# A change to a kernel

A Trainium2 kernel in raw Bass. Each change is traced through the code before it is run; then its result is given, and at the end why.

## The inputs

From the reference program:

~~~python
kernel_name = 'mk_seq_preln_d2_jaxref_r8_cf7c97'
~~~

The reference program's inputs, by name, type and shape:

~~~text
L0_attn_hidden_states: float32 [1, 1024, 512]
L0_attn_in_proj_w: float32 [10304, 512]
L0_attn_conv_weight: float32 [6144, 4]
L0_attn_conv_bias: float32 [6144]
L0_attn_dt_bias: float32 [64]
L0_attn_A_log: float32 [64]
L0_attn_D: float32 [64]
L0_attn_norm_weight: float32 [4096]
L0_attn_out_proj_w: float32 [512, 4096]
L0_ffn_gate_qweight: int32 [64, 1376]
L0_ffn_gate_scales: float32 [4, 1376]
L0_ffn_gate_qzeros: int32 [4, 172]
L0_ffn_gate_g_idx: int32 [512]
L0_ffn_up_qweight: int32 [64, 1376]
L0_ffn_up_scales: float32 [4, 1376]
L0_ffn_up_qzeros: int32 [4, 172]
L0_ffn_up_g_idx: int32 [512]
L0_ffn_down_qweight: int32 [172, 512]
L0_ffn_down_scales: float32 [10, 512]
L0_ffn_down_qzeros: int32 [10, 64]
L0_ffn_down_g_idx: int32 [1376]
L1_attn_Wq: float32 [512, 16, 32]
L1_attn_bq: float32 [16, 32]
L1_attn_Wk: float32 [512, 16, 8]
L1_attn_bk: float32 [16, 8]
L1_attn_Wv: float32 [512, 16, 8]
L1_attn_bv: float32 [16, 8]
L1_ffn_W_base: float32 [512, 512]
L1_ffn_b_base: float32 [512]
L1_ffn_W_router: float32 [8, 512]
L1_ffn_A: float32 [8, 16, 512]
L1_ffn_B: float32 [8, 512, 16]
~~~

## The kernel

This version passes the check below. Parts that the changes do not touch are left out, as marked.

~~~python
from contextlib import ExitStack
import numpy as np
import concourse.bass as bass
from concourse import mybir
F32 = mybir.dt.float32
F32R = mybir.dt.float32r
BF16 = mybir.dt.bfloat16
I32 = mybir.dt.int32
U32 = mybir.dt.uint32
ALU = mybir.AluOpType
ACT = mybir.ActivationFunctionType
AX = mybir.AxisListType
P = 128
L = 1024
D = 512
KT = D // P
HALF = L // 2
NC = L // P
CH = NC // 2
H = 64
HD = 64
G = 8
HG = H // G
GW = HG * HD
NS = 128
TAPS = 4
# ... lines 27 to 32 stand in the diff
NTHR = 63
KD = PART + PART * HG + NTHR
MASK = -32768.0
def wait(eng, sem, count):
    if isinstance(count, int) and count <= 0:
        return
    eng.wait_ge(sem, count)
def at(eng, value):
    return value if isinstance(value, int) else eng.snap(value)
def three_pass(pe, out, lhs, rhs, k_tiles):
    last = None
    for k in range(k_tiles):
        (lh, ll), (rh, rl) = lhs(k), rhs(k)
        for n, (a, b) in enumerate(((lh, rh), (lh, rl), (ll, rh))):
            last = pe.matmul(out, a, b, start=(k == 0 and n == 0), stop=(k == k_tiles - 1 and n == 2))
    return last
def mixer(nc, io, ctx, x_res, ident):
    def sb(name, shape, dt=F32):
        return ctx.enter_context(nc.sbuf_tensor(name, shape, dt))
    def pb(name):
        return ctx.enter_context(nc.psum_tensor(name, [P, 512], F32))
    def sem(name):
# ... lines 55 to 61 stand in the diff
    norm_w = sb("norm_scale", [P, G, GW // P])
    pre = sb("pre", [P, 2, HALF + TAPS - 1])
    halo = sb("halo", [P, TILES, TAPS - 1])
    conv = sb("conv", [P, 2, HALF])
    conv_th = sb("conv_th", [P, 2, HALF])
    xbc = sb("xbc", [P, TILES, L])
    d_lhs = sb("decay_lhs", [KD, 2, P], BF16)
    d_rhs = sb("decay_rhs", [KD, 2, HG * P], BF16)
    em = sb("em", [P, 2, HG * P])
    gm = sb("gm", [P, P])
    b_tok = sb("b_tok", [P, P])
    xs = sb("xs", [P, 2, GW])
    x_dt = sb("x_dt", [P, GW])
    x_w = sb("x_w", [P, GW])
    x_d = sb("x_d", [P, GW])
    y = sb("y", [P, 2, GW])
    gate_th = sb("gate_th", [P, GW])
    gate = sb("gate", [P, GW])
    z = sb("z", [P, GW])
    zt_hi = sb("zt_hi", [P, GW // P, P], F32R)
    zt_lo = sb("zt_lo", [P, GW // P, P], F32R)
    junk = sb("junk", [P, GW])
    state = sb("state", [P, GW])
    state_dec = sb("state_dec", [P, GW])
    dt_t = sb("dt_t", [P, NC, H])
    dtw_t = sb("dtw_t", [P, NC, H])
    ecum_t = sb("ecum_t", [P, NC, H])
    etot_t = sb("etot_t", [P, NC, H])
    head_g = sb("head_g", [P, 4, NC, HG])
    d_g = sb("d_g", [P, HG])
    tri = sb("tri_mask", [P, P])
    d_b = sb("d_b", [P, H])
    head_c = sb("head_consts", [P, 4])
    stats = sb("stats", [P, NC, 6])
    mean_var = sb("mean_var", [P, NC, 2])
    rstd = sb("rstd", [P, NC])
    m_half = sb("m_half", [P, 1])
    ss = sb("ss", [P, 2])
    ssv = sb("ssv", [P, 2])
    g_rstd = sb("g_rstd", [P, 2])
    xnt = xs
    p_tile, p_gate, p_d0, p_d1 = pb("p_tile"), pb("p_gate"), pb("p_d0"), pb("p_d1")
    p_x, p_in, p_y, p_gb = pb("p_x"), pb("p_in"), pb("p_y"), pb("p_gb")
    parts = nc.dram_tensor("cum_parts", [G, PART, HG, L], BF16, kind="Internal").ap()
    w_rows = io["w"].rearrange("n p c -> (n p) c")
# ... lines 107 to 118 stand in the diff
        sem(f"act_{k}") for k in ("xs", "e", "cin", "th", "tg", "zhi", "ss", "whi"))
    s_head = sem("ve_head")
    s_gm, s_m, s_halo, s_tap, s_xc, s_sg, s_zlo, s_res, s_t, s_y, s_z, s_stu, s_v, s_wloo = (
        sem(f"ve_{k}") for k in ("gm", "m", "halo", "tap", "xc", "sg", "zlo", "res", "t", "y", "z",
                                 "stu", "v", "wloo"))
    s_xdt, s_xw, s_xd, s_std, s_txd, s_rs, s_wlo = (
        sem(f"pool_{k}") for k in ("xdt", "xw", "xd", "std", "txd", "rs", "wlo"))
    MADE_IN = [(0, 1), (2, 3), (4,), (5,)]
    SPLIT_IN = {1: (0, 1), 2: (2, 3), 3: (4,), 4: (5,), 7: (6, 7, 8, 9)}
    LAST = NC * G - 1
    def half_cols(hf):
        return slice(hf * HALF, (hf + 1) * HALF)
    def conv_tiles(g, last, c):
        def made(c):
            if last and c >= CH:
                return []
            half = 2 * g + c // CH + 1
            return [(half * TILES + j, g + c // CH, j, 1 - c // CH) for j in MADE_IN[c % CH]]
        return (made(c - 1)[1:] if c % CH else []), made(c)
    def heads(k, c):
        return head_g[:, k, c, :].unsqueeze(2).broadcast_to([P, HG, HD])
# ... lines 140 to 157 stand in the diff
        for c in range(NC):
            sp.dma_start(x_res[:, c, :], io["x"][c * P:(c + 1) * P, :]).then_inc(s_x[c], 16)
            if c == 1:
                sp.dma_start(ident[:], io["ident"]).then_inc(s_const, 16)
                sp.dma_start(head_c[:, 0:2], io["head_c"]).then_inc(s_const, 16)
                sp.dma_start(z[:], io["w_dt"]).then_inc(s_const, 16)
        sp.dma_start(conv_w[:], io["conv_w"]).then_inc(s_const, 16)
        sp.dma_start(norm_w[:], io["norm_w"]).then_inc(s_const, 16)
        sp.dma_start(tri[:], io["tri"]).then_inc(s_const, 16)
        sp.dma_start(d_b[:], io["d"].broadcast_to([P, H])).then_inc(s_const, 16)
        for i in range(2):
            sp.dma_start(d_lhs[:, i, :], io["d_lhs"]).then_inc(s_dconst, 16)
# ... lines 170 to 183 stand in the diff
            wait(sp, s_d, n - 1)
            cs = slice(c * P, (c + 1) * P)
            sp.dma_start(d_lhs[PART:PART + PART * HG, c % 2, :],
                         parts.rearrange("g k h t -> (g k h) t")[bass.ds(lhs_row, PART * HG), cs])\
                .then_inc(s_dl[c % 2], 16)
            sp.dma_start(d_rhs[0:PART, c % 2, :].rearrange("k (h t) -> k h t", h=HG),
                         parts.rearrange("g k h t -> (g k) h t")[bass.ds(rhs_row, PART), :, cs])\
# ... lines 191 to 202 stand in the diff
        def group(g, last):
            for c in range(NC):
                if c + 2 < NC:
                    load_d(g, c + 2)
# ... lines 207 to 213 stand in the diff
                load_w(g, w)
        out_weights(0)
        group(0, False)
        with sp.Fori(1, G - 1) as g:
            out_weights(g)
            group(g, False)
        out_weights(G - 1)
        group(G - 1, True)
    @block.gpsimd
    def _(pool):
        def group(g, last):
            for c in range(NC):
                n = g * NC + c
                st = g * (NC - 1) + c
                if c > 0:
                    pool.wait_ge(s_stu, n)
                    pool.tensor_tensor(by_head(state_dec[:]), by_head(state[:]), heads(ETOT, c), ALU.mult)\
# ... lines 231 to 238 left out
                pool.tensor_tensor(by_head(x_dt[:]), by_head(xs[:, c % 2, :]), heads(DT, c), ALU.mult)\
# ... lines 240 to 243 left out
                pool.tensor_tensor(by_head(x_d[:]), by_head(xs[:, c % 2, :]),
                                   d_g[:].unsqueeze(2).broadcast_to([P, HG, HD]), ALU.mult)\
                    .then_inc(s_xd, 1)
                splits = () if last else SPLIT_IN.get(c, ())
                for w in splits[:2]:
                    w_rest(g + 1, w)
                if c > 0:
                    pool.wait_ge(s_t, st)
                    pool.wait_ge(s_xd, n + 1)
                    pool.tensor_tensor(y[:, c % 2, :], y[:, c % 2, :], x_d[:], ALU.add).then_inc(s_txd, 1)
                for w in splits[2:]:
                    w_rest(g + 1, w)
        def norm(m, slot):
            pool.wait_ge(s_v, m + 1)
            pool.tensor_tensor(g_rstd[:, slot:slot + 1], ssv[:, slot:slot + 1], m_half[:], ALU.pow).then_inc(s_rs, 1)
# ... lines 259 to 275 stand in the diff
        group(G - 1, True)
        norm(LAST, (NC - 1) % 2)
    @block.scalar
# ... lines 279 to 297 stand in the diff
            act.activation(conv_th[:, j % 2, :], conv[:, j % 2, :], ACT.Tanh).then_inc(s_th, 1)
        def z_round(m):
            act.wait_ge(s_zt, m + 1)
            act.activation(zt_hi[:].rearrange("p k t -> p (k t)"), p_in[:], ACT.Copy).then_inc(s_zhi, 1)
        def gate_tanh(m):
            act.wait_ge(s_gate, m + 1)
            wait(act, s_sg, m)
            act.activation(gate_th[:], p_gate[:], ACT.Tanh, scale=0.5).then_inc(s_tg, 1)
        def group(g, last):
            for c in range(NC):
                n = g * NC + c
                first = isinstance(g, int) and n == 0
                left, made = conv_tiles(g, last, c)
                splits = () if last else SPLIT_IN.get(c, ())
                for T, tg, j, _ in left:
                    tile_in(T, tg, j)
                act.wait_ge(s_xt, n + 1)
                wait(act, s_xd, n - 1)
                act.activation(xs[:, c % 2, :], p_x[:], ACT.Copy).then_inc(s_xs, 1)
                if not first:
# ... lines 318 to 320 left out
                for k, p in enumerate((p_d0, p_d1)):
                    act.activation(em[:, c % 2, k * 512:(k + 1) * 512], p[:], ACT.Exp).then_inc(s_e, 1)
# ... lines 323 to 328 left out
                for T, tg, j, _ in made[:1]:
                    tile_in(T, tg, j)
                    if not left:
                        tile_tanh(T, j)
                if c == 0:
                    wait(act, s_out, n)
                    w_round(g, TILES + KT)
                    w_round(g, TILES + KT + 1)
                for w in splits[2:]:
                    w_round(g + 1, w)
                act.wait_ge(s_y, n + 1)
                wait(act, s_ss, n)
                wait(act, s_v, n - 1)
                act.activation(junk[:], y[:, c % 2, :], ACT.Square, accum_out=ss[:, c % 2:c % 2 + 1])\
                    .then_inc(s_ss, 1)
                if left:
                    for T, tg, j, _ in made[:1]:
                        tile_tanh(T, j)
                if not (last and c == NC - 1):
                    gate_tanh(n + 1)
# ... lines 349 to 382 stand in the diff
            group(g, False)
        group(G - 1, True)
        z_round(LAST)
    @block.vector
    def _(ve):
        def first_taps(T, g, j, hf):
            s = j % 2
            wait(ve, s_tap, TAPS * (T - 1))
            if hf == 0:
                ve.memset(pre[:, s, 0:TAPS - 1], 0.0).then_inc(s_halo, 1)
            else:
                ve.tensor_copy(pre[:, s, 0:TAPS - 1], halo[:, j, :]).then_inc(s_halo, 1)
            ve.wait_ge(s_cin, 2 * (T + 1))
            ve.wait_ge(s_halo, T + 1)
            for k in range(TAPS - 2):
                tap(T, g, j, k)
        def tap(T, g, j, k):
            s = j % 2
            wait(ve, s_tap, TAPS * T + k)
            ve.scalar_tensor_tensor(out=conv[:, s, :], in0=pre[:, s, k:k + HALF],
                                    scalar=conv_w[:, bass.ds(g, 1), j, k],
                                    in1=conv[:, s, :], op0=ALU.mult, op1=ALU.add).then_inc(s_tap, 1)
        def last_tap(T, g, j, hf):
            tap(T, g, j, TAPS - 2)
            ve.tensor_copy(halo[:, j, :], pre[:, j % 2, HALF:HALF + TAPS - 1]).then_inc(s_tap, 1)
        def silu(T, g, j, hf):
            ve.wait_ge(s_th, T + 1)
            ve.scalar_tensor_tensor(out=xbc[:, j, half_cols(hf)], in0=conv_th[:, j % 2, :], scalar=1.0,
                                    in1=conv[:, j % 2, :], op0=ALU.add, op1=ALU.mult).then_inc(s_xc, 1)
        def variance(m, slot):
            ve.wait_ge(s_ss, m + 1)
            wait(ve, s_rs, m - 1)
            ve.tensor_scalar(ssv[:, slot:slot + 1], ss[:, slot:slot + 1], 1.0 / GW, EPS, ALU.mult, ALU.add)\
                .then_inc(s_v, 1)
        def z_rest(m):
            ve.wait_ge(s_zhi, m + 1)
            ve.tensor_tensor(zt_lo[:].rearrange("p k t -> p (k t)"), p_in[:],
                             zt_hi[:].rearrange("p k t -> p (k t)").bitcast(F32), ALU.subtract).then_inc(s_zlo, 1)
        def residual(m, c):
            ve.wait_ge(s_out, m + 1)
            ve.wait_ge(s_rs, m + 1)
            wait(ve, s_res, m)
            ve.scalar_tensor_tensor(out=x_res[:, c, :], in0=p_y[:], scalar=g_rstd[:, c % 2:c % 2 + 1],
                                    in1=x_res[:, c, :], op0=ALU.mult, op1=ALU.add).then_inc(s_res, 1)
        def gate_silu(m):
            ve.wait_ge(s_tg, m + 1)
            wait(ve, s_z, m)
            ve.scalar_tensor_tensor(out=gate[:], in0=gate_th[:], scalar=1.0, in1=p_gate[:],
                                    op0=ALU.add, op1=ALU.mult).then_inc(s_sg, 1)
# ... lines 432 to 438 stand in the diff
            wait(ve, s_xd, g * NC)
            wait(ve, s_t, g * (NC - 1))
            for k, a in enumerate((dt_t, dtw_t, ecum_t, etot_t)):
                ve.tensor_scalar(head_g[:, k, :, :], a[:, :, bass.ds(g * HG, HG)], 1.0, None, ALU.mult)\
                    .then_inc(s_head, 1)
            ve.tensor_scalar(d_g[:], d_b[:, bass.ds(g * HG, HG)], 1.0, None, ALU.mult).then_inc(s_head, 1)
            for c in range(NC):
                n = g * NC + c
                st = g * (NC - 1) + c
                first = isinstance(g, int) and n == 0
                left, made = conv_tiles(g, last, c)
                made = made[:1]
                if not first:
# ... lines 452 to 455 left out
                ve.tensor_tensor(gm[:], p_gb[:, 0:P], tri[:], ALU.mult).then_inc(s_gm, 1)
                ve.tensor_copy(b_tok[:], p_gb[:, P:2 * P]).then_inc(s_gm, 1)
                if not first:
# ... lines 459 to 487 left out
                if c > 0:
                    ve.wait_ge(s_std, st)
                    ve.tensor_tensor(state[:], p_x[:], state_dec[:], ALU.add).then_inc(s_stu, 1)
# ... lines 491 to 501 left out
                if c > 0:
                    ve.wait_ge(s_txd, st)
                    ve.tensor_tensor(y[:, c % 2, :], y[:, c % 2, :], p_y[:], ALU.add).then_inc(s_y, 1)
                else:
# ... lines 506 to 508 left out
                    ve.tensor_tensor(y[:, c % 2, :], x_d[:], p_y[:], ALU.add).then_inc(s_y, 1)
                ve.wait_ge(s_y, n + 1)
                ve.wait_ge(s_sg, n + 1)
                wait(ve, s_zt, n)
                ve.tensor_tensor(z[:], y[:, c % 2, :], gate[:], ALU.mult).then_inc(s_z, 1)
                if left:
                    for tile in made:
                        last_tap(*tile)
                        silu(*tile)
                if not (last and c == NC - 1):
                    gate_silu(n + 1)
# ... lines 520 to 555 stand in the diff
        ve.tensor_scalar(t_dt, t_w, -1.0, None, ALU.add).then_inc(dt_ve, 1)
        ve.reciprocal(t_rem, t_w).then_inc(dt_ve, 1)
        ve.wait_ge(dt_ve, 7)
        ve.tensor_tensor(t_dt, t_e, t_dt, ALU.subtract).then_inc(dt_ve, 1)
        ve.wait_ge(dt_ve, 8)
        ve.tensor_tensor(t_dt, t_dt, t_rem, ALU.mult).then_inc(dt_ve, 1)
        ve.wait_ge(dt_ve, 9)
        ve.wait_ge(dt_ac, 4)
        ve.tensor_tensor(t_dt, t_dt, t_r, ALU.add).then_inc(dt_ve, 1)
        ve.tensor_scalar(t_v, t_v, 0.0, None, ALU.max).then_inc(dt_ve, 1)
# ... lines 566 to 598 stand in the diff
            group(g, False)
        group(G - 1, True)
        variance(LAST, (NC - 1) % 2)
        z_rest(LAST)
# ... lines 603 to 614 stand in the diff
            pe.wait_ge(s_z, m + 1)
            for k in range(GW // P):
                mm = pe.transpose(p_in[:, k * P:(k + 1) * P], z[:, k * P:(k + 1) * P], ident[:])
            mm.then_inc(s_zt, 1)
        def gate_product(m, c):
            wait(pe, s_sg, m)
# ... lines 621 to 626 stand in the diff
                       lambda k: (w_hi[:, TILES + KT + k, :], w_lo[:, TILES + KT + k, :]), GW // P).then_inc(s_out, 1)
        def group(g, last):
            for c in range(NC):
                n = g * NC + c
                first = isinstance(g, int) and n == 0
                left, made = conv_tiles(g, last, c)
                cs = slice(c * P, (c + 1) * P)
                if c % CH == 0:
                    pe.wait_ge(s_xc, (2 * g + c // CH + 1) * TILES)
                wait(pe, s_stu, n)
# ... lines 637 to 642 stand in the diff
                pe.wait_ge(s_dl[c % 2], 32 * (g * (NC // 2) + c // 2 + 1))
                wait(pe, s_e, 2 * n)
                for k, p in enumerate((p_d0, p_d1)):
# ... lines 646 to 655 stand in the diff
                if not first:
                    out_product(n - 1)
                if c > 0:
                    pe.wait_ge(s_stu, n)
                    pe.wait_ge(s_zlo, n)
                    pe.matmul(p_in[:], xbc[:, TC, cs], state[:], start=True, stop=True).then_inc(s_inter, 1)
                pe.wait_ge(s_gm, 2 * (n + 1))
                pe.wait_ge(s_xw, n + 1)
                pe.wait_ge(s_xs, n + 1)
                pe.matmul(p_x[:], b_tok[:], x_w[:], start=True, stop=True).then_inc(s_stn, 1)
                pe.wait_ge(s_m, 2 * (n + 1))
                pe.wait_ge(s_xdt, n + 1)
                wait(pe, s_res, n)
                for h in range(HG):
# ... lines 670 to 681 stand in the diff
        for c in range(NC):
            pe.wait_ge(ln_xn, c + 1)
            wait(pe, ln_lo, c - 1)
# ... lines 685 to 707 stand in the diff
        group(0, False)
        with pe.Fori(1, G - 1) as g:
            group(g, False)
        group(G - 1, True)
        z_transpose(LAST)
        out_product(LAST)
INTER = 1376
# ... lines 715 to 719 left out
def swiglu_up(nc, io, ctx, x_res, h, wd_hi, wd_lo, ident):
    def sb(name, shape, dt=F32):
        return ctx.enter_context(nc.sbuf_tensor(name, shape, dt))
    def pb(name):
        return ctx.enter_context(nc.psum_tensor(name, [P, 512], F32))
    def sem(name):
        return ctx.enter_context(nc.semaphore(name))
# ... lines 727 to 732 left out
    w_hi = sb("f_w_hi", [P, 2, 512], F32R)
    w_lo = sb("f_w_lo", [P, 2, 512], F32R)
    g_th = sb("g_th", [P, 2, HALF])
    g_act = sb("g_act", [P, 2, HALF])
    rows = sb("f_rows", [P, 2, D])
# ... lines 738 to 750 left out
    stats = sb("f_stats", [P, NC, 6])
    mean_var = sb("f_mean_var", [P, NC, 2])
    rstd = sb("f_rstd", [P, NC])
    m_half = sb("f_m_half", [P, 1])
# ... lines 755 to 764 left out
    f_zero = sem("f_zero")
    f_small, f_gi, f_sc, f_sc2, f_zp, f_split = (sem(f"f_{k}") for k in ("small", "gi", "sc", "sc2", "zp", "split"))
    ln_st, ln_var, ln_rs, ln_xn, ln_tr, ln_hi, ln_lo = (sem(f"fln_{k}") for k in "abcdefg")
    s_q = [sem(f"f_q{m}") for m in range(3)]
    s_dq, s_g, s_u = (sem(f"f_pe_{k}") for k in ("dq", "g", "u"))
    s_unp, s_wz, s_wf, s_ga, s_h = (sem(f"f_ve_{k}") for k in ("unp", "wz", "wf", "ga", "h"))
    s_hi, s_th, s_lo, s_lod = sem("f_act_hi"), sem("f_act_th"), sem("f_pool_lo"), sem("f_ve_lod")
# ... lines 772 to 788 left out
    def _(sp):
        def load_q(t, m):
            row = at(sp, (3 * t + m) * P)
            wait(sp, s_unp, 3 * t + m - 2)
            sp.dma_start(q[:, m, :], q_rows[bass.ds(row, P), :]).then_inc(s_q[m], 16)
# ... lines 794 to 799 left out
        sp.dma_start(gi_gu, io["gi_gu"].broadcast_to([PART * GU, 2 * D])).then_inc(f_gi, 16)
        sp.dma_start(gi_d0, io["gi_d"][:, 0:L].broadcast_to([PART * GD, L])).then_inc(f_gi, 16)
        sp.dma_start(gi_d1, io["gi_d"][:, L:NI].broadcast_to([PART * GD, NI - L])).then_inc(f_gi, 16)
# ... lines 803 to 808 left out
        sp.wait_ge(f_sc, 32 * PART)
# ... lines 810 to 812 left out
        sp.dma_start(sc_d[0:PART * GD, :], sd_dram.rearrange("k p n -> (k p n)").rearrange("(r n) -> r n", n=D)).then_inc(f_sc2, 16)
# ... lines 814 to 819 left out
    def _(pool):
# ... lines 821 to 824 left out
        pool.memset(m_half[:], -0.5).then_inc(ln_rs, 1)
        for a in (sc_d, zp_d, hot_d):
            pool.memset(a[:], 0.0).then_inc(f_zero, 1)
        pool.wait_ge(ln_var, NC + 1)
        pool.wait_ge(ln_rs, 1)
        pool.tensor_tensor(rstd[:], rstd[:], m_half[:].broadcast_to([P, NC]), ALU.pow).then_inc(ln_rs, 1)
# ... lines 831 to 838 left out
    def _(act):
        def round_w(t, m, slot):
# ... lines 841 to 844 left out
            act.activation(dest(wd_hi, w_hi, t, m), wf[:, slot, :], ACT.Copy).then_inc(s_hi, 1)
        def tanh(t, hf):
            act.wait_ge(s_g, 2 * t + hf + 1)
            wait(act, s_ga, 2 * t + hf - 1)
            act.activation(g_th[:, hf, :], p_g[hf][:], ACT.Tanh, scale=0.5).then_inc(s_th, 1)
        for c in range(NC):
            act.wait_ge(ln_tr, c + 1)
            act.activation(xn_hi[:, :, c * P:(c + 1) * P], p_g[c % 2][:].rearrange("p (k t) -> p k t", k=KT),
                           ACT.Copy).then_inc(ln_hi, 1)
# ... lines 854 to 864 left out
    def _(ve):
        def dequant(t, m, slot):
# ... lines 867 to 874 left out
            ve.tensor_tensor(wz[:, slot, :], q4[:, slot, :], p_z[slot][:], ALU.subtract).then_inc(s_wz, 1)
# ... lines 876 to 880 left out
            ve.tensor_tensor(wf[:, slot, :], wz[:, slot, :], p_s[slot][:], ALU.mult).then_inc(s_wf, 1)
        ve.wait_ge(f_small, 96)
        src = sc_raw
        for k in range(PART):
            wait(ve, f_split, 2 * k)
            ve.tensor_copy(sc_part[k][:], src[:]).then_inc(f_split, 1)
            if k < PART - 1:
                ve.wait_ge(f_split, 2 * k + 1)
                ve.tensor_tensor(sc_rest[:], src[:], sc_part[k][:], ALU.subtract).then_inc(f_split, 1)
            src = sc_rest
# ... lines 891 to 893 left out
        for gi, hot, groups, col in ((gi_gu, hot_gu[:], GU, 0), (gi_d0, hot_d[0:PART * GD, 0:L], GD, 1),
# ... lines 895 to 897 left out
            ve.tensor_scalar(below, gi, 0.0, float(groups), ALU.is_lt, ALU.mult).then_inc(f_zp, 1)
            ve.wait_ge(f_zp, n + 1)
            ve.tensor_tensor(below, below, gi, ALU.add).then_inc(f_zp, 1)
# ... lines 901 to 914 left out
        for c in range(NC):
            ve.bn_stats(stats[:, c, :], x_res[:, c, :]).then_inc(ln_st, 1)
        for c in range(NC):
            ve.wait_ge(ln_st, c + 1)
            ve.bn_aggr(mean_var[:, c, :], stats[:, c, :]).then_inc(ln_var, 1)
        ve.wait_ge(ln_var, NC)
        ve.tensor_scalar(rstd[:], mean_var[:, :, 1], EPS, None, ALU.add).then_inc(ln_var, 1)
        ve.wait_ge(ln_rs, 2)
        def ln_rest(c):
            ve.wait_ge(ln_hi, c + 1)
            ve.tensor_tensor(xn_lo[:, :, c * P:(c + 1) * P], p_g[c % 2][:].rearrange("p (k t) -> p k t", k=KT),
                             xn_hi[:, :, c * P:(c + 1) * P].bitcast(F32), ALU.subtract).then_inc(ln_lo, 1)
        for c in range(NC):
            wait(ve, ln_tr, c - 1)
            ve.tensor_scalar(rows[:, c % 2, :], x_res[:, c, :], mean_var[:, c, 0:1], rstd[:, c:c + 1],
                             ALU.subtract, ALU.mult).then_inc(ln_xn, 1)
# ... lines 931 to 935 left out
        def gate(t, hf):
            ve.wait_ge(s_th, 2 * t + hf + 1)
            wait(ve, s_h, 2 * t + hf - 1)
            ve.scalar_tensor_tensor(out=g_act[:, hf, :], in0=g_th[:, hf, :], scalar=1.0, in1=p_g[hf][:],
                                    op0=ALU.add, op1=ALU.mult).then_inc(s_ga, 1)
        def down_rest(t, slot):
            ve.wait_ge(s_hi, 3 * t + 3)
            ve.tensor_tensor(wd_lo[:, bass.ds(t, 1), :].rearrange("p a n -> p (a n)"), wf[:, slot, :],
                             dest(wd_hi, w_hi, t, 2).bitcast(F32), ALU.subtract).then_inc(s_lod, 1)
        def inner(t, hf):
            ve.wait_ge(s_u, 2 * t + hf + 1)
            ve.wait_ge(s_ga, 2 * t + hf + 1)
            ve.scalar_tensor_tensor(out=h[:, bass.ds(t, 1), half_of(hf)].rearrange("p a t -> p (a t)"),
                                    in0=g_act[:, hf, :], scalar=0.5, in1=p_u[hf][:],
                                    op0=ALU.mult, op1=ALU.mult).then_inc(s_h, 1)
# ... lines 951 to 963 left out
    def _(pe):
        def spread(t, m, slot):
# ... lines 966 to 976 left out
            for k in range(KT):
                r = slice(m * D + k * P, m * D + (k + 1) * P)
                mm = pe.matmul(p_s[slot][:, k * P:(k + 1) * P], hot_gu[:, r], sc_gu[:, cols], start=True, stop=True)
            mm.then_inc(s_dq, 1)
        def product(t, m, hf):
            p, done = ((p_g, s_g), (p_u, s_u))[m]
            wait(pe, (s_ga, s_h)[m], 2 * t + hf - 1)
            if hf == 0:
                pe.wait_ge(s_lo, 2 * t + m + 1)
            three_pass(pe, p[hf][:],
                       lambda k: (w_hi[:, m, k * P:(k + 1) * P], w_lo[:, m, k * P:(k + 1) * P]),
                       lambda k: (xn_hi[:, k, half_of(hf)], xn_lo[:, k, half_of(hf)]), KT).then_inc(done, 1)
        for c in range(NC):
            pe.wait_ge(ln_xn, c + 1)
            wait(pe, ln_lo, c - 1)
            for k in range(KT):
                mm = pe.transpose(p_g[c % 2][:, k * P:(k + 1) * P], rows[:, c % 2, k * P:(k + 1) * P], ident[:])
# ... lines 994 to 1024 left out
def token_tiles(nc, io, ctx, x_res, h, wd_hi, wd_lo, ident):
    def sb(name, shape, dt=F32):
        return ctx.enter_context(nc.sbuf_tensor(name, shape, dt))
    def pb(name):
        return ctx.enter_context(nc.psum_tensor(name, [P, 512], F32))
    def sem(name):
        return ctx.enter_context(nc.semaphore(name))
# ... lines 1032 to 1055 left out
    m_half = sb("t_m_half", [P, 1])
# ... lines 1057 to 1070 left out
        sem(f"t_ve_{k}") for k in ("add", "ln2", "n2", "lo2", "qkv", "m1", "s", "den", "att", "x3", "ln3",
                                   "n3", "lo3", "rt", "hw", "lo4", "fin"))
# ... lines 1073 to 1289 left out
    def _(pe):
        def step(i):
            b, c, d = i - 1, i - 2, i - 3
            if live(b):
                pe.wait_ge(v_n2, b + 1)
                wait(pe, v_lo2, b)
                for k in range(KT):
                    mm = pe.transpose(p_t2[:, k * P:(k + 1) * P], rows2[:, k * P:(k + 1) * P], ident[:])
# ... lines 1298 to 1307 left out
            if live(c):
                pe.wait_ge(v_n3, c + 1)
                wait(pe, v_lo3, c)
                for k in range(KT):
                    mm = pe.transpose(p_t3[:, k * P:(k + 1) * P], rows3[:, k * P:(k + 1) * P], ident[:])
                mm.then_inc(s_t3, 1)
            if live(d):
                pe.wait_ge(v_lo4, d + 1)
                for n, (x, w) in enumerate(((hw_hi, wl_hi), (hw_hi, wl_lo), (hw_lo, wl_hi))):
                    mm = pe.matmul(p_c[:], x[:], w[:], start=False, stop=(n == 2))
# ... lines 1318 to 1325 left out
            if live(c):
# ... lines 1327 to 1333 left out
                for k in range(KT):
                    for n, (x, w) in enumerate(((n3_hi, wb_hi), (n3_hi, wb_lo), (n3_lo, wb_hi))):
                        mm = pe.matmul(p_c[:], x[:, k, :], w[:, k, :], start=(k == 0 and n == 0), stop=False)
                mm.then_inc(s_c, 1)
        pipeline(step)
def program(nc, io, stages=4):
    with ExitStack() as outer:
        def sb(ctx, name, shape, dt=F32):
            return ctx.enter_context(nc.sbuf_tensor(name, shape, dt))
        x_res = sb(outer, "x_res", [P, NC, D])
        ident = sb(outer, "identity", [P, P])
# ... lines 1345 to 1430 left out
~~~

## The check

Each version is built for the chip and then run in the instruction-level simulator with its race detector on. The run must end, and the outputs must be finite and agree with the reference within bounds. A version can fail by a data race, a semaphore race, a deadlock, NaN or inf, wrong values, a read of memory that it has not written, or a refusal by the build. The simulator fills memory that was never written with NaN and refuses most reads of bytes that still belong to an earlier tile. The race detector takes semaphore waits and drains, with what follows from them, as order. Queue order serves between TensorE's matmuls and transposes, except in the row-tile case below; on another engine it does not order a compute instruction's write after an earlier compute instruction's read, whatever the distance. It also counts as data races, when nothing orders them, two engines on one PSUM bank and 32-partition quadrant, reads included; two matmuls from different row tiles of one tiling mode into one bank and quadrant; and two Pool instructions in which different Q7 cores both read or both write the same 16 partitions, the cores being counted from each operand's start partition. A wait on an engine's compute instruction covers its earlier compute instructions. Most reads of SBUF or PSUM bytes last written under another tensor's name are refused, padding included.

## Change 1, to the kernel above

~~~diff
--- before.py
+++ after.py
@@ -27,6 +27,7 @@
 TILES = GW // P + 2
 TB, TC = TILES - 2, TILES - 1
 WT = TILES + KT + GW // P
+RAW = 4
 EPS = 1e-5
 LOG_FLOOR = -87.0
 PART = 3
@@ -55,7 +56,7 @@
         return ctx.enter_context(nc.semaphore(name))
     xn_hi = sb("xn_hi", [P, KT, L], F32R)
     xn_lo = sb("xn_lo", [P, KT, L], F32R)
-    w_raw = sb("w_raw", [P, 2, 512])
+    w_raw = sb("w_raw", [P, RAW, 512])
     w_hi = sb("w_hi", [P, WT, 512], F32R)
     w_lo = sb("w_lo", [P, WT, 512], F32R)
     conv_w = sb("conv_taps", [P, G, TILES, TAPS + 1])
@@ -107,12 +108,13 @@
     s_x = [sem(f"s_x{i}") for i in range(NC)]
     s_const = sem("s_const")
     s_halved = sem("s_halved")
-    s_raw = [sem("s_raw0"), sem("s_raw1")]
+    s_raw = [sem(f"s_raw{i}") for i in range(RAW)]
     s_dl = [sem("s_dl0"), sem("s_dl1")]
     s_parts = sem("s_parts")
     s_dconst = sem("s_dconst")
     ln_st, ln_var, ln_rs, ln_xn, ln_tr, ln_hi, ln_lo = (sem(f"ln_{k}") for k in "abcdefg")
     dt_mm, dt_ve, dt_ac, dt_tp = (sem(f"dt_{k}") for k in ("mm", "ve", "ac", "tp"))
+    s_split_dt = sem("s_split_dt")
     s_xt, s_gb, s_d, s_prj, s_gate, s_zt, s_out, s_inter, s_intra, s_stn = (
         sem(f"pe_{k}") for k in ("xt", "gb", "d", "prj", "gate", "zt", "out", "inter", "intra", "stn"))
     s_xs, s_e, s_cin, s_th, s_tg, s_zhi, s_ss, s_whi = (
@@ -140,18 +142,11 @@
     DT, DTW, ECUM, ETOT = range(4)
     def by_head(ap):
         return ap.rearrange("p (h d) -> p h d", h=HG)
-    def rows(ap):
-        return ap.rearrange("p (a t) -> p a t", a=2)
-    t_v = xbc[0:H, 0:2, HALF:L]
-    t_a = xbc[0:H, 2:4, HALF:L]
-    t_dt = xbc[0:H, 4:6, HALF:L]
-    t_e = rows(em[0:H, 0, :])
-    t_cum = rows(em[0:H, 1, :])
-    t_w = y[0:H, :, :]
-    t_r = pre[0:H, :, 0:HALF]
-    t_rem = conv[0:H, :, :]
-    t_parts = [rows(x[0:H, 0:GW].bitcast(BF16)) for x in (x_dt, x_w, x_d)]
-    t_mask = rows(junk[0:H, :].bitcast(BF16))
+    t_v, t_a, t_dt, t_r, t_rem = (xbc[:, j, HALF:L] for j in range(5))
+    t_e, t_cum = em[:, 0, 0:HALF], em[:, 1, 0:HALF]
+    t_w = y[:, 0, :]
+    t_parts = [x[:, 0:GW // 2].bitcast(BF16) for x in (x_dt, x_w, x_d)]
+    t_mask = junk[:, 0:GW // 2].bitcast(BF16)
     block = ctx.enter_context(nc.Block())
     @block.sync
     def _(sp):
@@ -170,14 +165,13 @@
             sp.dma_start(d_rhs[:, i, :], io["d_rhs"]).then_inc(s_dconst, 16)
         def load_w(g, w):
             row = at(sp, (g * WT + w) * P)
-            if w < 2:
-                split, count = s_wloo, g * (GW // P) - 1 + w
-            elif w < TILES + KT + 2:
-                split, count = s_wlo, g * (TILES + KT) + w - 1
+            if w >= RAW:
+                split, count = s_wlo, g * (TILES + KT) + w - RAW + 1
             else:
-                split, count = s_wloo, g * (GW // P) + w - TILES - KT - 1
+                before = w + (WT - 1 - w) // RAW * RAW
+                split, count = s_wloo, (g - 1) * (GW // P) + before - TILES - KT + 1
             wait(sp, split, at(sp, count))
-            sp.dma_start(w_raw[:, w % 2, :], w_rows[bass.ds(row, P), :]).then_inc(s_raw[w % 2], 16)
+            sp.dma_start(w_raw[:, w % RAW, :], w_rows[bass.ds(row, P), :]).then_inc(s_raw[w % RAW], 16)
         def load_d(g, c):
             n = g * NC + c
             lhs_row, rhs_row = at(sp, g * PART * HG), at(sp, g * PART)
@@ -191,12 +185,12 @@
                 .then_inc(s_dl[c % 2], 16)
         for w in range(TILES + KT):
             load_w(0, w)
-        wait(sp, dt_ve, 15)
         for k in range(PART):
-            for g in range(G):
-                sp.dma_start(parts[g, k].rearrange("h (a t) -> h a t", a=2), t_parts[k][g * HG:(g + 1) * HG])\
+            wait(sp, dt_ve, 13 + k)
+            for a in range(2):
+                sp.dma_start(parts[:, k, :, a * HALF:(a + 1) * HALF], t_parts[k][a * H:(a + 1) * H, :])\
                     .then_inc(s_parts, 16)
-        sp.wait_ge(s_parts, 16 * PART * G)
+        sp.wait_ge(s_parts, 16 * PART * 2)
         sp.wait_ge(s_dconst, 64)
         load_d(0, 0)
         load_d(0, 1)
@@ -207,7 +201,7 @@
                 elif not last:
                     load_d(g + 1, c + 2 - NC)
                 if not last:
-                    for w in {0: (0, 1), 1: (2, 3), 2: (4, 5), 3: (6, 7), 7: (8, 9)}.get(c, ()):
+                    for w in {0: (0, 1, 2, 3), 1: (4, 5), 2: (6, 7), 4: (8, 9)}.get(c, ()):
                         load_w(g + 1, w)
         def out_weights(g):
             for w in range(TILES + KT, WT):
@@ -259,17 +253,16 @@
         def w_rest(g, w):
             n = g * WT + w
             pool.wait_ge(s_whi, n + 1)
-            pool.tensor_tensor(w_lo[:, w, :], w_raw[:, w % 2, :], w_hi[:, w, :].bitcast(F32), ALU.subtract)\
+            pool.tensor_tensor(w_lo[:, w, :], w_raw[:, w % RAW, :], w_hi[:, w, :].bitcast(F32), ALU.subtract)\
                 .then_inc(s_wlo, 1)
         pool.memset(m_half[:], -0.5).then_inc(ln_rs, 1)
-        for w in range(2):
+        pool.wait_ge(ln_rs, 1)
+        for c in range(NC):
+            pool.wait_ge(ln_var, 2 * (c + 1))
+            pool.tensor_tensor(rstd[:, c:c + 1], rstd[:, c:c + 1], m_half[:], ALU.pow).then_inc(ln_rs, 1)
+        for w in range(TILES + KT):
             w_rest(0, w)
-        pool.wait_ge(ln_var, NC + 1)
-        pool.wait_ge(ln_rs, 1)
-        pool.tensor_tensor(rstd[:], rstd[:], m_half[:].broadcast_to([P, NC]), ALU.pow).then_inc(ln_rs, 1)
-        for w in range(2, TILES + KT):
-            w_rest(0, w)
-        pool.wait_ge(s_parts, 16 * PART * G)
+        pool.wait_ge(s_parts, 16 * PART * 2)
         group(0, False)
         with pool.Fori(1, G - 1) as g:
             group(g, False)
@@ -279,19 +272,20 @@
     def _(act):
         def w_round(g, w):
             n = g * WT + w
-            act.wait_ge(s_raw[w % 2], 16 * (g * (WT // 2) + w // 2 + 1))
+            act.wait_ge(s_raw[w % RAW], 16 * (g * len(range(w % RAW, WT, RAW)) + w // RAW + 1))
             if w < TILES + KT:
-                act.activation(w_hi[:, w, :], w_raw[:, w % 2, :], ACT.Copy).then_inc(s_whi, 1)
+                act.activation(w_hi[:, w, :], w_raw[:, w % RAW, :], ACT.Copy).then_inc(s_whi, 1)
             else:
                 k = w - TILES - KT
-                act.activation(w_hi[:, w, :], w_raw[:, w % 2, :], ACT.Copy, scale=norm_w[:, bass.ds(g, 1), k])\
+                act.activation(w_hi[:, w, :], w_raw[:, w % RAW, :], ACT.Copy, scale=norm_w[:, bass.ds(g, 1), k])\
                     .then_inc(s_whi, 1)
-        def tile_in(T, g, j):
+        def tile_in(T, g, j, bank=0):
+            p = (p_tile, p_d1)[bank]
             s = j % 2
             act.wait_ge(s_prj, T + 1)
             wait(act, s_xc, T - 1)
-            act.activation(pre[:, s, TAPS - 1:], p_tile[:], ACT.Copy).then_inc(s_cin, 1)
-            act.activation(conv[:, s, :], p_tile[:], ACT.Identity, bias=conv_w[:, bass.ds(g, 1), j, TAPS],
+            act.activation(pre[:, s, TAPS - 1:], p[:], ACT.Copy).then_inc(s_cin, 1)
+            act.activation(conv[:, s, :], p[:], ACT.Identity, bias=conv_w[:, bass.ds(g, 1), j, TAPS],
                            scale=conv_w[:, bass.ds(g, 1), j, TAPS - 1]).then_inc(s_cin, 1)
         def tile_tanh(T, j):
             act.wait_ge(s_tap, TAPS * (T + 1))
@@ -349,34 +343,34 @@
                 if c == 0:
                     w_round(g, TILES + KT + 2)
                     w_round(g, TILES + KT + 3)
-        w_round(0, 0)
-        w_round(0, 1)
         for c in range(NC):
             act.wait_ge(ln_tr, c + 1)
             act.activation(xn_hi[:, :, c * P:(c + 1) * P], (p_x, p_in)[c % 2][:].rearrange("p (k t) -> p k t", k=KT),
                            ACT.Copy).then_inc(ln_hi, 1)
+            if c >= CH:
+                w_round(0, c - CH)
         act.wait_ge(s_halved, 2)
-        w_round(0, 2)
-        w_round(0, 3)
         act.wait_ge(dt_ve, 4)
         act.activation(t_e, t_v, ACT.Abs).then_inc(dt_ac, 1)
         act.wait_ge(dt_ac, 1)
         act.activation(t_e, t_e, ACT.Exp, scale=-1.0).then_inc(dt_ac, 1)
         act.activation(head_c[:, 3:4], head_c[:, 1:2], ACT.Exp).then_inc(dt_ac, 1)
+        act.wait_ge(dt_ve, 5)
+        act.activation(t_r, t_w, ACT.Ln).then_inc(dt_ac, 1)
         w_round(0, 4)
         w_round(0, 5)
-        act.wait_ge(dt_ve, 5)
-        act.activation(t_r, t_w, ACT.Ln).then_inc(dt_ac, 1)
-        for w in range(6, TILES + KT):
+        tile_in(0, 0, 0, 0)
+        tile_in(1, 0, 1, 1)
+        for w in range(TILES, TILES + KT):
             w_round(0, w)
         act.wait_ge(dt_tp, 4)
         act.activation(ecum_t[:].rearrange("p c h -> p (c h)"), p_y[:], ACT.Exp).then_inc(dt_ac, 1)
         act.activation(dtw_t[:].rearrange("p c h -> p (c h)"), p_gb[:], ACT.Exp).then_inc(dt_ac, 1)
         act.activation(etot_t[:].rearrange("p c h -> p (c h)"), p_d0[:], ACT.Exp).then_inc(dt_ac, 1)
-        act.wait_ge(dt_ve, 15)
         for j in range(TILES):
-            tile_in(j, 0, j)
             tile_tanh(j, j)
+            if j + 2 < TILES:
+                tile_in(j + 2, 0, j + 2, j % 2)
         gate_tanh(0)
         group(0, False)
         with act.Fori(1, G - 1) as g:
@@ -432,7 +426,7 @@
         def w_rest(g, w):
             k = w - TILES - KT
             ve.wait_ge(s_whi, g * WT + w + 1)
-            ve.scalar_tensor_tensor(out=w_lo[:, w, :], in0=w_raw[:, w % 2, :], scalar=norm_w[:, bass.ds(g, 1), k],
+            ve.scalar_tensor_tensor(out=w_lo[:, w, :], in0=w_raw[:, w % RAW, :], scalar=norm_w[:, bass.ds(g, 1), k],
                                     in1=w_hi[:, w, :].bitcast(F32), op0=ALU.mult, op1=ALU.subtract)\
                 .then_inc(s_wloo, 1)
         def group(g, last):
@@ -520,36 +514,42 @@
                 if c == 0:
                     w_rest(g, TILES + KT + 2)
                     w_rest(g, TILES + KT + 3)
-        for c in range(NC):
-            ve.wait_ge(s_x[c], 16)
-            ve.bn_stats(stats[:, c, :], x_res[:, c, :]).then_inc(ln_st, 1)
-            ve.wait_ge(ln_st, c + 1)
-            ve.bn_aggr(mean_var[:, c, :], stats[:, c, :]).then_inc(ln_var, 1)
-        ve.wait_ge(ln_var, NC)
-        ve.tensor_scalar(rstd[:], mean_var[:, :, 1], EPS, None, ALU.add).then_inc(ln_var, 1)
-        ve.wait_ge(s_const, 16 * 7)
-        ve.tensor_scalar(conv_w[:], conv_w[:], 0.5, None, ALU.mult).then_inc(s_halved, 1)
-        ve.tensor_scalar(norm_w[:], norm_w[:], 0.5, None, ALU.mult).then_inc(s_halved, 1)
-        ve.tensor_copy(w_hi[:, WT - 1, :], z[:]).then_inc(ln_st, 1)
-        ve.wait_ge(ln_st, NC + 1)
-        ve.tensor_tensor(w_lo[:, WT - 1, :], z[:], w_hi[:, WT - 1, :].bitcast(F32), ALU.subtract)\
-            .then_inc(dt_ve, 1)
-        ve.wait_ge(ln_rs, 2)
         def ln_rest(c):
             ve.wait_ge(ln_hi, c + 1)
             ve.tensor_tensor(xn_lo[:, :, c * P:(c + 1) * P], (p_x, p_in)[c % 2][:].rearrange("p (k t) -> p k t", k=KT),
                              xn_hi[:, :, c * P:(c + 1) * P].bitcast(F32), ALU.subtract).then_inc(ln_lo, 1)
-        for c in range(NC):
-            wait(ve, ln_tr, c - 1)
-            ve.tensor_scalar(xnt[:, c % 2, :], x_res[:, c, :], mean_var[:, c, 0:1], rstd[:, c:c + 1],
-                             ALU.subtract, ALU.mult).then_inc(ln_xn, 1)
-            if c > 0:
-                ln_rest(c - 1)
-        ln_rest(NC - 1)
+        for c in range(NC + 2):
+            if c < NC:
+                ve.wait_ge(s_x[c], 16)
+                ve.bn_stats(stats[:, c, :], x_res[:, c, :]).then_inc(ln_st, 1)
+            if 2 <= c:
+                ln_rest(c - 2)
+            if c < NC:
+                ve.wait_ge(ln_st, c + 1)
+                ve.bn_aggr(mean_var[:, c, :], stats[:, c, :]).then_inc(ln_var, 1)
+                ve.wait_ge(ln_var, 2 * c + 1)
+                ve.tensor_scalar(rstd[:, c:c + 1], mean_var[:, c, 1:2], EPS, None, ALU.add).then_inc(ln_var, 1)
+            if 1 <= c <= NC:
+                ve.wait_ge(ln_rs, c + 1)
+                wait(ve, ln_tr, c - 2)
+                ve.tensor_scalar(xnt[:, (c - 1) % 2, :], x_res[:, c - 1, :], mean_var[:, c - 1, 0:1],
+                                 rstd[:, c - 1:c], ALU.subtract, ALU.mult).then_inc(ln_xn, 1)
+            if c == CH:
+                ve.wait_ge(s_const, 16 * 7)
+                ve.tensor_scalar(conv_w[:], conv_w[:], 0.5, None, ALU.mult).then_inc(s_halved, 1)
+                ve.tensor_scalar(norm_w[:], norm_w[:], 0.5, None, ALU.mult).then_inc(s_halved, 1)
+            if c == CH + 1:
+                ve.tensor_copy(w_hi[:, WT - 1, :], z[:]).then_inc(dt_ve, 1)
+                ve.memset(t_mask, 1.0).then_inc(dt_ve, 1)
+                ve.wait_ge(dt_ve, 2)
+                ve.tensor_tensor(w_lo[:, WT - 1, :], z[:], w_hi[:, WT - 1, :].bitcast(F32), ALU.subtract)\
+                    .then_inc(s_split_dt, 1)
+                ve.memset(t_mask[:, 0:HALF:P], 0.0).then_inc(s_split_dt, 1)
         for a in range(2):
+            rows = slice(a * H, (a + 1) * H)
             ve.wait_ge(dt_mm, a + 1)
-            ve.tensor_scalar(t_v[:, a, :], (p_d0, p_d1)[a][0:H, :], head_c[0:H, 0:1], None, ALU.add).then_inc(dt_ve, 1)
-        ve.memset(t_mask, 1.0).then_inc(dt_ve, 1)
+            ve.tensor_scalar(t_v[rows], (p_d0, p_d1)[a][rows, :], head_c[rows, 0:1], None, ALU.add)\
+                .then_inc(dt_ve, 1)
         ve.wait_ge(dt_ac, 2)
         ve.tensor_scalar(t_w, t_e, 1.0, None, ALU.add).then_inc(dt_ve, 1)
         ve.wait_ge(dt_ve, 5)
@@ -566,33 +566,34 @@
         ve.wait_ge(dt_ve, 11)
         ve.tensor_tensor(t_dt, t_dt, t_v, ALU.add).then_inc(ln_st, 1)
         ve.tensor_scalar(head_c[:, 2:3], head_c[:, 3:4], -1.0, None, ALU.mult).then_inc(ln_st, 1)
-        ve.memset(t_mask[:, :, 0:HALF:P], 0.0).then_inc(ln_st, 1)
+        ve.wait_ge(ln_st, NC + 2)
+        ve.tensor_scalar(t_a, t_dt, head_c[:, 2:3], LOG_FLOOR, ALU.mult, ALU.max).then_inc(ln_st, 1)
+        ve.wait_ge(ln_st, NC + 3)
+        ve.wait_ge(s_split_dt, 2)
+        ve.tensor_tensor_scan(t_cum, t_mask, t_a, 0.0, ALU.mult, ALU.add).then_inc(ln_st, 1)
         ve.wait_ge(ln_st, NC + 4)
-        ve.tensor_scalar(t_a, t_dt, head_c[0:H, 2:3], LOG_FLOOR, ALU.mult, ALU.max).then_inc(ln_st, 1)
-        ve.wait_ge(ln_st, NC + 5)
-        for a in range(2):
-            ve.tensor_tensor_scan(t_cum[:, a, :], t_mask[:, a, :], t_a[:, a, :], 0.0, ALU.mult, ALU.add)\
-                .then_inc(ln_st, 1)
-        ve.wait_ge(ln_st, NC + 7)
-        cum_c = t_cum.rearrange("p a (c t) -> p (a c) t", t=P)
-        ve.tensor_tensor(t_rem.rearrange("p a (c t) -> p (a c) t", t=P), cum_c[:, :, P - 1:P].broadcast_to([H, NC, P]),
+        cum_c = t_cum.rearrange("p (c t) -> p c t", t=P)
+        ve.tensor_tensor(t_rem.rearrange("p (c t) -> p c t", t=P), cum_c[:, :, P - 1:P].broadcast_to([P, CH, P]),
                          cum_c, ALU.subtract).then_inc(dt_ve, 1)
         ve.tensor_copy(t_parts[0], t_cum).then_inc(dt_ve, 1)
         ve.wait_ge(dt_ve, 13)
         ve.tensor_tensor(t_r, t_cum, t_parts[0], ALU.subtract).then_inc(ln_st, 1)
-        ve.wait_ge(ln_st, NC + 8)
+        ve.wait_ge(ln_st, NC + 5)
         ve.tensor_copy(t_parts[1], t_r).then_inc(dt_ve, 1)
         ve.wait_ge(dt_ve, 14)
         ve.tensor_tensor(t_parts[2], t_r, t_parts[1], ALU.subtract).then_inc(dt_ve, 1)
+        first_taps(0, 0, 0, 0)
+        last_tap(0, 0, 0, 0)
         ve.wait_ge(dt_tp, 4)
         ve.tensor_copy(dt_t[:].rearrange("p c h -> p (c h)"), p_gate[:]).then_inc(dt_ve, 1)
+        for j in range(TILES):
+            if j + 1 < TILES:
+                first_taps(j + 1, 0, j + 1, 0)
+                last_tap(j + 1, 0, j + 1, 0)
+            silu(j, 0, j, 0)
         ve.wait_ge(dt_ac, 7)
         ve.wait_ge(dt_ve, 16)
         ve.tensor_tensor(dtw_t[:], dtw_t[:], dt_t[:], ALU.mult).then_inc(dt_ve, 1)
-        for j in range(TILES):
-            first_taps(j, 0, j, 0)
-            last_tap(j, 0, j, 0)
-            silu(j, 0, j, 0)
         gate_silu(0)
         group(0, False)
         with ve.Fori(1, G - 1) as g:
@@ -603,12 +604,12 @@
         residual(LAST, NC - 1)
     @block.tensor
     def _(pe):
-        def conv_tile(T, g, j, hf):
-            wait(pe, s_cin, 2 * T)
+        def conv_tile(T, g, j, hf, bank=None):
+            wait(pe, s_cin, 2 * T if bank is None else 2 * (T - 1))
             if hf == 0:
                 pe.wait_ge(s_whi, g * WT + j + 1)
                 pe.wait_ge(s_wlo, g * (TILES + KT) + j + 1)
-            three_pass(pe, p_tile[:],
+            three_pass(pe, (p_d1 if bank else p_tile)[:],
                        lambda k: (w_hi[:, j, k * P:(k + 1) * P], w_lo[:, j, k * P:(k + 1) * P]),
                        lambda k: (xn_hi[:, k, half_cols(hf)], xn_lo[:, k, half_cols(hf)]), KT).then_inc(s_prj, 1)
         def z_transpose(m):
@@ -621,6 +622,13 @@
             cs = slice(c * P, (c + 1) * P)
             three_pass(pe, p_gate[:], lambda k: (xn_hi[:, k, cs], xn_lo[:, k, cs]),
                        lambda k: (w_hi[:, TILES + k, :], w_lo[:, TILES + k, :]), KT).then_inc(s_gate, 1)
+        def next_gate(g, last, n, c):
+            if c + 1 < NC:
+                gate_product(n + 1, c + 1)
+            elif not last:
+                pe.wait_ge(s_whi, (g + 1) * WT + TILES + KT)
+                pe.wait_ge(s_wlo, (g + 2) * (TILES + KT))
+                gate_product(n + 1, 0)
         def out_product(m):
             pe.wait_ge(s_zlo, m + 1)
             three_pass(pe, p_y[:], lambda k: (zt_hi[:, k, :], zt_lo[:, k, :]),
@@ -637,6 +645,8 @@
                 for j in range(GW // P):
                     mm = pe.transpose(p_x[:, j * P:(j + 1) * P], xbc[:, j, cs], ident[:])
                 mm.then_inc(s_xt, 1)
+                if not first:
+                    z_transpose(n - 1)
                 wait(pe, s_gm, 2 * n)
                 pe.transpose(p_gb[:, P:2 * P], xbc[:, TB, cs], ident[:])
                 pe.matmul(p_gb[:, 0:P], xbc[:, TB, cs], xbc[:, TC, cs], start=True, stop=True).then_inc(s_gb, 1)
@@ -646,10 +656,10 @@
                     mm = pe.matmul(p[:], d_lhs[:, c % 2, :], d_rhs[:, c % 2, k * 512:(k + 1) * 512],
                                    start=True, stop=True)
                 mm.then_inc(s_d, 1)
-                if not first:
-                    z_transpose(n - 1)
                 for tile in made[:1]:
                     conv_tile(*tile)
+                if not made:
+                    next_gate(g, last, n, c)
                 if c == 1:
                     pe.wait_ge(s_whi, (g + 1) * WT)
                     pe.wait_ge(s_wloo, (g + 1) * (GW // P))
@@ -670,12 +680,8 @@
                     mm = pe.matmul(p_y[:, h * HD:(h + 1) * HD], em[:, c % 2, h * P:(h + 1) * P],
                                    x_dt[:, h * HD:(h + 1) * HD], start=True, stop=True)
                 mm.then_inc(s_intra, 1)
-                if c + 1 < NC:
-                    gate_product(n + 1, c + 1)
-                elif not last:
-                    pe.wait_ge(s_whi, (g + 1) * WT + TILES + KT)
-                    pe.wait_ge(s_wlo, (g + 2) * (TILES + KT))
-                    gate_product(n + 1, 0)
+                if made:
+                    next_gate(g, last, n, c)
                 for tile in made[1:]:
                     conv_tile(*tile)
         pe.wait_ge(s_const, 16 * 7)
@@ -685,23 +691,26 @@
             for k in range(KT):
                 mm = pe.transpose((p_x, p_in)[c % 2][:, k * P:(k + 1) * P], xnt[:, c % 2, k * P:(k + 1) * P], ident[:])
             mm.then_inc(ln_tr, 1)
-        pe.wait_ge(dt_ve, 1)
+        pe.wait_ge(s_split_dt, 1)
         for a in range(2):
             pe.wait_ge(ln_lo, CH * (a + 1))
             three_pass(pe, (p_d0, p_d1)[a][:],
                        lambda k: (w_hi[:, WT - 1, k * P:(k + 1) * P], w_lo[:, WT - 1, k * P:(k + 1) * P]),
                        lambda k: (xn_hi[:, k, half_cols(a)], xn_lo[:, k, half_cols(a)]), KT).then_inc(dt_mm, 1)
         conv_tile(0, 0, 0, 0)
+        pe.wait_ge(dt_ve, 4)
+        conv_tile(1, 0, 1, 0, 1)
         pe.wait_ge(dt_ve, 12)
         for src, dst in ((t_dt, p_gate), (t_cum, p_y), (t_rem, p_gb), (None, p_d0)):
             for c in range(NC):
-                a, b = c // CH, (c % CH) * P
-                rows_c = src[:, a, b:b + P] if src is not None \
-                    else t_cum[:, a, b + P - 1:b + P].broadcast_to([H, P])
-                mm = pe.transpose(dst[:, c * H:(c + 1) * H], rows_c, ident[0:H, 0:H])
+                rows, b = slice(c // CH * H, (c // CH + 1) * H), (c % CH) * P
+                rows_c = src[rows, b:b + P] if src is not None \
+                    else t_cum[rows, b + P - 1:b + P].broadcast_to([H, P])
+                mm = pe.transpose(dst[:, c * H:(c + 1) * H], rows_c, ident[rows, rows])
             mm.then_inc(dt_tp, 1)
-        for j in range(1, TILES):
-            conv_tile(j, 0, j, 0)
+        for j in range(2, TILES):
+            conv_tile(j, 0, j, 0, j % 2)
+        pe.wait_ge(dt_ve, 16)
         pe.wait_ge(s_whi, TILES + KT)
         pe.wait_ge(s_wlo, TILES + KT)
         gate_product(0, 0)
~~~

### Trace

1. Hunks in order.
- `RAW = 4`; `w_raw` goes from 2 to 4 slots; `s_raw` becomes four semaphores; `s_split_dt` is new.
- The dt temporaries become 128-partition views of xbc, em, y, x_dt/x_w/x_d and junk. Half `a` of the sequence sits on partitions 64a..64a+63.
- SP: new `load_w` waits, six stores into `parts`, and a new prefetch table.
- Pool: one rstd pow per chunk.
- ACT: reordered rounds, and `tile_in` gains a `bank`.
- VE: merged norm loop, early mask, renumbered counts, taps interleaved with silu.
- PE: two banks for the first tiles, `next_gate`, moved `z_transpose`, and transposes taken from `src[rows, ...]`.

2. Weight slots. TILES=6, KT=4, WT=14. Slots 0 and 1 serve four weights a group, slots 2 and 3 serve three, which matches `len(range(w % RAW, WT, RAW))`. For w=0..3, `before` is 12, 13, 10, 11, so `s_wloo` must reach (g-1)*4+3, +4, +1, +2. Those are exactly the VE `w_rest` of the slot's previous user. For w>=4 the count is g*10+w-3, the Pool `w_rest` of w-4. Pool waits `s_whi` first, so ACT's read is covered too. At g=0 the first four counts are at most 0 and are skipped. The counts hold.

3. Space: w_raw adds 4096 B. Summing in bytes: xn 32768, w_raw 8192, w_hi/w_lo 57344, conv_w and norm_w 1088, pre and halo 4192, conv and conv_th 8192, xbc 24576, d_lhs/d_rhs 4608, em 8192, gm and b_tok 1024, xs 4096, x_dt/x_w/x_d 6144, y 4096, gate_th/gate/z 6144, zt 4096, junk 2048, states 4096, four dt tables 8192, head_g and d_g 1056, tri and d_b 768, small ones 332, x_res and ident 16896. The total is 208140 against about 212,800. The printed tensors fit.

4. Norm loop. At c, `ln_var` is 2c+1 after bn_aggr and 2c+2 after the eps add. Pool waits 2(c+1) and raises `ln_rs` to c+2. VE waits `ln_rs` c+1 for chunk c-1, which is right. xnt slot (c-1)%2 was last used by chunk c-3; `wait(ve, ln_tr, c - 2)` covers it. `ln_rest(c-2)` needs the normalised chunk c-2, issued one trip earlier. PE's `wait(pe, ln_lo, c - 1)` frees p_x/p_in. No cycle at c=0, 4 or 9.

5. dt counts. dt_ve: copy 1, mask 2, t_v 3 and 4, t_w 5, then 6 to 11, t_rem 12, parts 13 to 15, dt_t 16. ACT waits 4 and 5, SP waits 13+k, PE waits 4, 12 and 16. ln_st: NC, t_dt NC+1, head_c NC+2, t_a NC+3, scan NC+4, t_r NC+5. All agree. The scan waits `s_split_dt` 2, which follows the zeroing at columns 0, 128, 256, 384.

6. Do rows 64..127 of p_d1 hold dt? That needs columns 64..127 of each 128-column block of `w_dt` to repeat the weights, and head_c likewise. The preparation lines are left out, so nothing is concluded. The `parts` store pairs [8,8,512] with [64,512], both 32768 elements in the same order; the builder's view of unequal dims is not shown.

7. First conv tiles. T=1 writes p_d1 after `dt_ve` 4, when VE has read it. T=2..5 wait `s_cin` 2, 4, 6, 8, the tile two earlier in the same bank. ACT `tile_in(j+2)` waits `s_xc` j+1, freeing conv, pre and conv_th. VE runs taps(1) before silu(0), and ACT has issued tile_in(1) by then, so there is no deadlock. Group 0's decay write to p_d1 comes after `s_xc` 6, hence after tile_in(5). Ordered.

8. The transposes. For each of p_gate, p_y, p_gb and p_d0, c runs 0..7 with `rows, b = slice(c // CH * H, (c // CH + 1) * H), (c % CH) * P`. Trips c=0..3 read partitions 0..63 with `ident[0:64, 0:64]`; trips c=4..7 read partitions 64..127 with `ident[64:128, 64:128]`. Both blocks are identities and the output columns c*64..c*64+63 are right, so the arithmetic is sound. Operands agree on their start partition.

9. Do these instructions stay ordered? The contraction is K=64. The Trainium skill's TensorE page says the row tile follows the SBUF start partition of the operands. Trips 0..3 therefore use the row tile at 0 and trips 4..7 the row tile at 64, of one mode. The output `dst[:, c * H:(c + 1) * H]` covers all 128 partitions of one [P, 512] fp32 tensor: 2 KiB, one bank, all four quadrants. So c=3 and c=4 write the same bank and quadrants from different row tiles.

10. What lies between c=3 and c=4? Only `mm = pe.transpose(...)`; the sole increment, `mm.then_inc(dt_tp, 1)`, comes after the loop, and there is no wait inside. Disjoint columns do not help: the PSUM page says two TensorE writes from different row tiles of one tiling mode into one bank and quadrant raise the collision, and that software must synchronise them. Queue order is not accepted across such row tiles. The old code used `src[:, a, b:b + P]` on partitions 0..63 with `ident[0:H, 0:H]`, a single row tile, so the hazard is new. It occurs in all four destinations, first in p_gate.

11. Remaining places. `next_gate` runs before `out_product` only where `made` is empty; its `s_sg` count of n+1 was met by gate_silu(n) in the preceding trip. `z_transpose(n-1)` moves ahead of the p_gb work and keeps `s_z`.

12. Weighing: semaphores, slots and aliases close. The w_dt layout is unseen. The row-tile conflict in p_gate between trips 3 and 4 is present on every schedule, before group 0 starts. The forecast is a data race on a PSUM bank reported at those transposes.

Verdict before the run: it fails with a data race (chance of passing: 6 in 100).

### Result

The version failed with a data race.

~~~text
PsumBankConflict: PSUM bank conflict (core 0): PE WRITE(p_gate) and the earlier PE WRITE(p_gate) both use PSUM bank 1, partitions 0-31, and nothing orders them: the earlier instruction is PE instruction #84 and engine PE is only synchronized with PE instructions through #56. PSUM collision: two Tensor Engine matmuls from different row tiles (stationary operands at SBUF partitions 0 and 64, tiling mode 64x128) write the same PSUM bank quadrant (partitions 0-127 and 0-127) without ordering. The PE array runs different row tiles of one tiling mode concurrently; on trn2 this is NRT error 1004 (PSUM_COLLISION) at 4 or more fp32 columns per matmul and silently wrong sums at 1-2 columns.
Prior Instruction I-4100 :  PE Matmult out=[dt.float32@p_gate_set+192:[[512, 128], [1, 64]]] in=[dt.float32@identity_set:[[128, 64], [1, 64]], dt.float32@xbc_set+2944:[[6144, 64], [1, 128]]] start_tensor_calc=True stop_tensor_calc=True is_transpose=True tile_size=(64, 128) tile_position=(0, 0) 
Current Instruction I-4101 :  PE Matmult out=[dt.float32@p_gate_set+256:[[512, 128], [1, 64]]] in=[dt.float32@identity_set+8256:[[128, 64], [1, 64]], dt.float32@xbc_set+395776:[[6144, 64], [1, 128]]] start_tensor_calc=True stop_tensor_calc=True is_transpose=True tile_size=(64, 128) tile_position=(64, 0) 
~~~

## Trying a fix

Steps 9 and 10 found this: I-4100 is trip c=3 into p_gate+192 from row tile 0, I-4101 trip c=4 into p_gate+256 from row tile 64. PE must wait on its lower-half transposes before starting the upper ones, in all four destinations.

~~~diff
--- before.py
+++ after.py
@@ -702,11 +702,17 @@
         conv_tile(1, 0, 1, 0, 1)
         pe.wait_ge(dt_ve, 12)
-        for src, dst in ((t_dt, p_gate), (t_cum, p_y), (t_rem, p_gb), (None, p_d0)):
-            for c in range(NC):
-                rows, b = slice(c // CH * H, (c // CH + 1) * H), (c % CH) * P
-                rows_c = src[rows, b:b + P] if src is not None \
-                    else t_cum[rows, b + P - 1:b + P].broadcast_to([H, P])
-                mm = pe.transpose(dst[:, c * H:(c + 1) * H], rows_c, ident[rows, rows])
-            mm.then_inc(dt_tp, 1)
+        for a in range(2):
+            rows = slice(a * H, (a + 1) * H)
+            for src, dst in ((t_dt, p_gate), (t_cum, p_y), (t_rem, p_gb), (None, p_d0)):
+                for c in range(a * CH, (a + 1) * CH):
+                    b = (c % CH) * P
+                    rows_c = src[rows, b:b + P] if src is not None \
+                        else t_cum[rows, b + P - 1:b + P].broadcast_to([H, P])
+                    mm = pe.transpose(dst[:, c * H:(c + 1) * H], rows_c, ident[rows, rows])
+                if a == 1:
+                    mm.then_inc(dt_tp, 1)
+            if a == 0:
+                mm.then_inc(dt_mm, 1)
+                pe.wait_ge(dt_mm, 3)
         for j in range(2, TILES):
             conv_tile(j, 0, j, 0, j % 2)
~~~

All sixteen transposes from row tile 0 finish before `pe.wait_ge(dt_mm, 3)` lets row tile 64 start, so every shared bank is ordered. The third dt_mm increment follows PE's wait for dt_ve 12, hence follows VE's waits for dt_mm 1 and 2. dt_tp still ends at 4. The remaining risk is hidden: the unseen w_dt and head_c layout for partitions 64 to 127, or a later race. That lowers the chance moderately. Chance of passing: 85 in 100.

The patched version failed with a data race.

~~~text
RaceCondition: Single-core race (core 0)
READ(dtw_t) without proper synchronization with prior op WRITE(dtw_t) which is DVE instruction #102, but this READ is only synchronized with DVE instructions through #99.
Prior Instruction I-2168 : DVE TensorTensor wait:S[dt_ve]>=16 out=[dt.float32@dtw_t_set:[[512, 128], [1, 512]]] in=[dt.float32@dtw_t_set:[[512, 128], [1, 512]], dt.float32@dt_t_set:[[512, 128], [1, 512]]] op=AluOpType.mult  update:S[dt_ve]++1
Current Instruction I-2172 : DVE TensorScalarPtr out=[dt.float32@head_g_set+64:[[256, 128], [1, 64]]] in=[dt.float32@dtw_t_set:[[512, 128], [64, 8], [1, 8]], 1] op0=AluOpType.mult reverse0=False op1=AluOpType.bypass reverse1=False apply_transpose=False is_tensor_scalar_addr=False is_scalar_tensor_tensor=False is_tensor_tensor_scan=False negate_second_output=False  update:S[ve_head]++1
~~~

### A second try, on top of the first

The bank conflict no longer shows; another fault that it hid now does. DVE instruction #102, I-2168, multiplies dtw_t in place and raises dt_ve from 16 to 17. I-2172 reads dtw_t into head_g+64, the k=1 trip of the head copies in `group(0, False)`, with DVE synchronized only through #99. Change 1 moved the product from before the first taps to after the last `silu`. The taps' later waits on s_tap used to cover it; now only `gate_silu(0)` stands between, and its s_tg wait does not cover it. At g=0 the printed waits on s_xd and s_t have count 0. A repair has to supply a wait for dt_ve 17 before the group. Placing it after `gate_silu(0)` keeps the new order; dt_t, ecum_t and etot_t are already covered by dt_ve 16 and dt_ac 7.

~~~diff
--- before.py
+++ after.py
@@ -596,4 +596,5 @@
         ve.tensor_tensor(dtw_t[:], dtw_t[:], dt_t[:], ALU.mult).then_inc(dt_ve, 1)
         gate_silu(0)
+        ve.wait_ge(dt_ve, 17)
         group(0, False)
         with ve.Fori(1, G - 1) as g:
~~~

The product is the seventeenth dt_ve increment, so the added wait covers instruction #102 before any head copy reads dtw_t. It cannot deadlock: the increment belongs to an instruction already issued on the same queue, whose own waits the engine has passed. The count is safe because nothing printed raises dt_ve again. A later race in a group, or wrong values from the unseen w_dt layout, could still show. Chance of passing: 86 in 100.

The patched version passed the check.

The run confirms both edits together under the check; the patched version was not run on a chip. The patch cures both faults: the half-by-half wait orders the row tiles, and the dt_ve wait covers the product. It gives up overlap between lower and upper transposes, across banks too. The second try's "now only `gate_silu(0)` stands between" is inexact: the k=0 head copy also lies there. Its "A repair has to supply a wait for dt_ve 17 before the group" is too strict: the wait is needed only before the k=1 head copy, and moving the product back ahead of the later taps would also cover it. No printed place needs the same mending.

## Why change 1 failed

The PSUM page decides the first fault: different row tiles of one tiling mode may not share a bank quadrant unless software orders them. Before the change only partitions 0..63 fed these transposes, so there was one row tile. A chip would be harmed: the page gives error 1004 at 4 or more columns, and each matmul has 64. For the second, a Vector read after a Vector write needs a wait; later tap waits had supplied it.

The trace in hindsight. The forecast was right. Steps 9 and 10 decided it.

Step 12 is false in "semaphores, slots and aliases close": the `dtw_t` product raises dt_ve to 17, and no wait reached it before `head_g` was filled. The second run reported this as a race. With `gate_silu(0)` and the `dt_t` copy into `head_g` in between, harm on a chip is unclear there.

Step 6 rested on left-out preparation. The patched version keeps that layout and the store into `parts` and passes, which settles them for the simulator. The space sum recounts to 208140.

To carry over. When a change spreads TensorE operands over several SBUF start partitions with K below 128, list the row tile, the tiling mode and the PSUM bank of each matmul and look for a wait or a drain between any two, adjacent or not, that write one bank quadrant from different row tiles of one tiling mode. When work is moved from behind a write, check which of its waits had covered that write.
